# A change to a kernel

A Trainium2 kernel in raw Bass. Each change is traced through the code before it is run; then its result is given, and at the end why.

## The inputs

From the reference program:

~~~python
kernel_name = 'mk_seq_preln_d1_jaxref_r8_11cc29'
~~~

The reference program's inputs, by name, type and shape:

~~~text
L0_attn_x: float32 [4, 256, 512]
L0_attn_in_proj_w: float32 [18560, 512]
L0_attn_conv_w: float32 [10240, 1, 4]
L0_attn_conv_b: float32 [10240]
L0_attn_dt_bias: float32 [128]
L0_attn_A_log: float32 [128]
L0_attn_D: float32 [128]
L0_attn_norm_w: float32 [8192]
L0_attn_out_proj_w: float32 [512, 8192]
L0_ffn_w1: float32 [1792, 512]
L0_ffn_w1_scale: float32 [14, 4]
L0_ffn_w3: float32 [1792, 512]
L0_ffn_w3_scale: float32 [14, 4]
L0_ffn_w2: float32 [512, 1792]
L0_ffn_w2_scale: float32 [4, 14]
~~~

## The kernel

This version passes the check below. Parts that the changes do not touch are left out, as marked.

~~~python
from contextlib import ExitStack
import concourse.bass as bass
from concourse import mybir
F32 = mybir.dt.float32
F32R = mybir.dt.float32r
BF16 = mybir.dt.bfloat16
ALU = mybir.AluOpType
ACT = mybir.ActivationFunctionType
AX = mybir.AxisListType.X
P = 128
B, S, HID = 4, 256, 512
H, HD, N, G, K = 128, 64, 128, 8, 4
INTER = H * HD
TOK = B * S
HALF = TOK // 2
TT = TOK // P
KD = HID // P
TILES = INTER // P
TPG = TILES // G
PAR = K + 3
FF = 1792
FC = 256
NFC = FF // FC
QB = 128
FP8_MAX = 448.0
EPS = 1e-5
UNITS = 6
SLOT = [0, 1, 2, 3, 0, 1]
class Tally:
    def __init__(self, sem, start, step, window=0):
        self.sem, self.start, self.step, self.win = sem, start, step, window
    def at(self, g, j, n):
        return g * (TPG * self.step + self.win) + j * self.step + (self.start + n)
    def window(self, g, n):
        return g * (TPG * self.step + self.win) + (TPG * self.step + self.start + n)
def over_tiles(eng, step, window):
    with eng.Fori(0, G - 1) as g:
        with eng.Fori(0, TPG // 2) as p:
# ... lines 39 to 41 left out
    with eng.Fori(0, TPG // 2 - 1) as p:
        step(G - 1, 2 * p, 0, True, True)
        step(G - 1, 2 * p + 1, 1, True, True)
    step(G - 1, TPG - 2, 0, True, False)
    step(G - 1, TPG - 1, 1, False, False)
    window(G - 1, False)
def over_chunks(eng, chunk):
    with eng.Fori(0, NFC // 2) as p:
        chunk(2 * p, 0, True)
        chunk(2 * p + 1, 1, True)
# ... lines 52 to 58 stand in the diff
        def sem(name):
            return ctx.enter_context(nc.semaphore(name))
        xhi = sb("xhi", [P, KD, TOK], F32R)
        xlo = sb("xlo", [P, KD, TOK], F32R)
        gated = sb("gated", [P, TPG, TOK])
        resid = sb("resid", [P, TT, HID])
        wo_hi = sb("wo_hi", [P, TPG, HID], F32R)
        wo_lo = sb("wo_lo", [P, TPG, HID], F32R)
        wo_raw = sb("wo_raw", [P, HID])
        w_raw = sb("w_raw", [P, 2, HID])
        w_hi = sb("w_hi", [P, 2, 2, HID], F32R)
        w_lo = sb("w_lo", [P, 2, 2, HID], F32R)
        g_hi = sb("g_hi", [P, 2, 4, P], F32R)
        g_lo = sb("g_lo", [P, 2, 4, P], F32R)
        v = sb("v", [P, 2, HALF])
        hs = sb("hs", [P, 2, TOK])
        gate = sb("gate", [P, 2, TOK])
        xdt = sb("xdt", [P, TT, P])
# ... lines 77 to 84 stand in the diff
        ident = sb("ident", [P, P])
        upto = sb("upto", [P, P])
        after = sb("after", [P, P])
        ones = sb("ones", [P, 1])
        par_sb = sb("par_sb", [P, TILES, PAR])
        parbc_sb = sb("parbc_sb", [P, G, 2, K + 1])
        bias_bc = sb("bias_bc", [P, H])
        nega_bc = sb("nega_bc", [P, H])
        stats = sb("stats", [P, 2, 6])
        mv = sb("mv", [P, TT, 2])
        rstd = sb("rstd", [P, TT])
        minus_half = sb("minus_half", [P, TT])
        rg = sb("rg", [P, TT])
        qs = sb("qs", [P, 2, 4])
        qr = sb("qr", [P, 2, 4])
        flat = gated[:, :, :].rearrange("p a f -> p (a f)")
        xn = flat[:, 0:2 * HID].rearrange("p (a f) -> p a f", a=2)
        pre = [flat[:, i * TOK:(i + 1) * TOK] for i in range(TPG)]
# ... lines 103 to 106 left out
        rev, revrem = dte[:, 0:HALF], dte[:, HALF:TOK]
        r_part = flat[:, 4 * TOK:6 * TOK].bitcast(BF16)[:, 0:3 * TOK].rearrange("p (k f) -> p k f", k=3)
        neg_part = flat[:, 6 * TOK:8 * TOK].bitcast(BF16)[:, 0:3 * TOK].rearrange("p (k f) -> p k f", k=3)
        rev_part = pre[0].bitcast(BF16)[:, 0:3 * HALF].rearrange("p (k f) -> p k f", k=3)
        f_raw = [M[:, 0:2, :].rearrange("p a f -> p (a f)"), M[:, 2:4, :].rearrange("p a f -> p (a f)"),
                 cb[:, 0:2, :].rearrange("p a f -> p (a f)")]
        fh = flat[:, 3 * TOK:4 * TOK].rearrange("p (a f) -> p a f", a=4)
# ... lines 114 to 122 left out
        def bank(name):
            return ctx.enter_context(nc.psum_tensor(name, [P, HALF], F32))
        proj = [bank("proj0"), bank("proj1")]
        diff = [bank("diff0"), bank("diff1")]
        ybank = [bank("y0"), bank("y1")]
        trb = bank("trb")
        misc = bank("misc")
        xbank = proj + diff
        bc_banks = ((diff, proj), (proj, diff))
        s_x = [sem(f"x{t}_loaded") for t in range(TT)]
        s_par = sem("params_loaded")
        s_wdt = sem("wdt_loaded")
        s_ffs = sem("ffn_scales_loaded")
        s_const = sem("consts_made")
# ... lines 137 to 146 left out
        s_dtv = sem("dt_biased")
# ... lines 148 to 152 left out
        s_expa = sem("exp_a_log")
# ... lines 154 to 159 left out
        s_rows = sem("rows_stored")
        s_raw = [sem("w_raw0_loaded"), sem("w_raw1_loaded")]
        s_rowq = [sem("rows_even_loaded"), sem("rows_odd_loaded")]
        s_out = sem("out_stored")
        split = Tally(sem("w_split"), 6, 2, 2)
        upper = Tally(sem("w_upper"), 6, 2, 2)
        ready = Tally(sem("proj_ready"), 8, 4, 4)
        taken = Tally(sem("proj_taken"), 8, 4, 4)
        tap = Tally(sem("tap_done"), 6, 2, 4)
        convs = Tally(sem("conv_inner"), 12, 4, 8)
        tanh = Tally(sem("tanh_done"), 8, 4, 4)
        silu = Tally(sem("silu_done"), 6, 2, 4)
# ... lines 172 to 180 stand in the diff
        sqs = Tally(sem("squares_done"), 0, 2)
        sacc = Tally(sem("squares_added"), 2, 2)
        woraw = Tally(sem("wo_raw_loaded"), 0, 16)
        woscaled = Tally(sem("wo_scaled"), 0, 1)
        wohi = Tally(sem("wo_upper"), 0, 1)
        wolo = Tally(sem("wo_lower"), 1, 1)
        varr = Tally(sem("var_ready"), 0, 0, 1)
        rdone = Tally(sem("rms_done"), 0, 0, 2)
        rroot = Tally(sem("rms_root"), 0, 0, 1)
        zeroed = Tally(sem("squares_zeroed"), 1, 0, 1)
        ghi = Tally(sem("g_upper"), 1, 0, 16)
        glo = Tally(sem("g_lower"), 2, 0, 16)
        gused = Tally(sem("g_used"), 2, 0, 16)
        oadded = Tally(sem("out_added"), 2, 0, TT)
        cbr = Tally(sem("cb_ready"), 1, 0, 1)
        cbd = Tally(sem("cb_done"), 3, 0, 3)
# ... lines 197 to 211 left out
        def halves(t, h):
            return t[:, h * HALF:(h + 1) * HALF]
        def per_batch(ap):
            return ap.rearrange("p (b s) -> p b s", b=2)
        @block.sync
        def _(sp):
            for t in range(TT):
                sp.dma_start(resid[:, t, :], x[t * P:(t + 1) * P, :]).then_inc(s_x[t], 16)
                if t == 1:
                    sp.dma_start(wdt_raw, wdt).then_inc(s_wdt, 16)
                    sp.dma_start(bias_bc[:, :], dt_bias.partition_broadcast(P)).then_inc(s_par, 16)
                    sp.dma_start(nega_bc[:, :], a_log.partition_broadcast(P)).then_inc(s_par, 16)
            sp.dma_start(par_sb[:, :, :], par).then_inc(s_par, 16)
            sp.dma_start(parbc_sb[:, :, :, :], parbc).then_inc(s_par, 16)
            def load_pair(n, before):
                for i in range(2):
                    if before is not None:
                        sp.wait_ge(split.sem, before + (i - 1))
                    sp.dma_start(w_raw[:, i, :], win[n, i, :, :]).then_inc(s_raw[i], 16)
# ... lines 231 to 249 stand in the diff
                sp.dma_start(wo_raw[:, :], wout[TPG * g + j, :, :]).then_inc(woraw.sem, 16)
                if nxt:
                    sp.wait_ge(dready.sem, dready.at(g, j, 1))
                    load_rows(TPG * g + j + 1, 1 - par_)
                if nxt2:
                    load_pair(9 * g + j + 3, split.at(g, j, 0))
            def window(g, nxt):
                if nxt:
                    load_pair(9 * g + 11, split.window(g, 0))
            over_tiles(sp, step, window)
            sp.wait_ge(yready.sem, yready.window(G - 1, 0))
            sp.wait_ge(mdone.sem, mdone.window(G - 1, 0))
            def load_ffn(c, first):
                for w, src in enumerate((w1, w3, w2)):
                    if not first:
                        sp.wait_ge(f_hid, 3 * c + w - 2)
                        sp.wait_ge(f_lod, 3 * c + w - 2)
                    sp.dma_start(f_raw[w], src[c, :, :]).then_inc(f_ld[w], 16)
            sp.dma_start(s1_sb[:, :, :, :], s1.partition_broadcast(P)).then_inc(s_ffs, 16)
            sp.dma_start(s3_sb[:, :, :, :], s3.partition_broadcast(P)).then_inc(s_ffs, 16)
            sp.dma_start(s2_sb[:, :, :, :], s2.partition_broadcast(P)).then_inc(s_ffs, 16)
            load_ffn(0, True)
            with sp.Fori(1, NFC) as c:
                load_ffn(c, False)
            for t in range(TT):
                sp.wait_ge(f_acc, TT * (NFC - 1) + t + 3)
                sp.dma_start(out[t * P:(t + 1) * P, :], resid[:, t, :]).then_inc(s_out, 16)
            sp.wait_ge(s_out, 16 * TT)
        @block.gpsimd
        def _(pool):
            e = nc.gpsimd
            pool.sem_inc(gdone.sem, 2)
            pool.sem_inc(sacc.sem, 2)
            pool.sem_inc(glo.sem, 2)
            pool.sem_inc(wolo.sem, 1)
            e.memset(ident[:, :], 0.0).then_inc(s_const, 1)
            e.memset(upto[:, :], 1.0).then_inc(s_const, 1)
            e.memset(after[:, :], 1.0).then_inc(s_const, 1)
            e.memset(minus_half[:, :], -0.5).then_inc(s_const, 1)
            pool.wait_ge(s_const, 4)
            e.affine_select(out=ident[:, :], in_=ident[:, :], compare_op=ALU.not_equal, fill=1.0,
                            base=0, pattern=[[-1, P]], channel_multiplier=1).then_inc(s_const, 1)
            e.affine_select(out=upto[:, :], in_=upto[:, :], compare_op=ALU.is_ge, fill=0.0,
                            base=0, pattern=[[1, P]], channel_multiplier=-1).then_inc(s_const, 1)
            e.affine_select(out=after[:, :], in_=after[:, :], compare_op=ALU.is_gt, fill=0.0,
                            base=0, pattern=[[-1, P]], channel_multiplier=1).then_inc(s_const, 1)
            def roots(n, at, first, count):
                pool.wait_ge(n["var"], at)
                cols = slice(first, first + count)
# ... lines 299 to 306 stand in the diff
            e.tensor_tensor(wo_lo[:, 0, :], wdt_raw, wo_hi[:, 0, :].bitcast(F32), ALU.subtract)\
                .then_inc(s_wdt_split, 1)
# ... lines 309 to 317 left out
            wholes = ((acum, rem, r_part), (rev, revrem, rev_part))
# ... lines 319 to 326 left out
            def step(g, j, par_, nxt, nxt2):
# ... lines 328 to 330 left out
                e.tensor_tensor(wo_lo[:, bass.ds(j, 1), :].rearrange("p a f -> p (a f)"), wo_raw[:, :],
                                wo_hi[:, bass.ds(j, 1), :].rearrange("p a f -> p (a f)").bitcast(F32),
# ... lines 333 to 335 left out
                for h in range(2):
                    pool.wait_ge(ysum.sem, ysum.at(g, j, h + 1))
                    pool.wait_ge(taken.sem, taken.at(g, j, 0))
                    e.tensor_tensor(gated[:, bass.ds(j, 1), h * HALF:(h + 1) * HALF],
                                    hs[:, par_:par_ + 1, h * HALF:(h + 1) * HALF],
                                    gate[:, par_:par_ + 1, h * HALF:(h + 1) * HALF], ALU.mult)\
                        .then_inc(gdone.sem, 1)
                for h in range(2 if nxt else 0):
                    pool.wait_ge(gdone.sem, gdone.at(g, j, h + 1))
                    pool.wait_ge(sacc.sem, sacc.at(g, j, h - 1))
                    pool.sem_inc(s_held_p)
                    one = gated[:, bass.ds(j, 1), h * HALF:(h + 1) * HALF]
                    e.tensor_tensor(sq[:, h:h + 1, :], one, one, ALU.mult).then_inc(sqs.sem, 1)
# ... lines 349 to 354 left out
            def window(g, nxt):
                def lower(i):
                    t, kk = i // 2, i % 2
                    pool.wait_ge(ghi.sem, ghi.window(g, i + 1))
                    if i == 0:
                        pool.wait_ge(gdone.sem, gdone.window(g, 0))
                    pool.wait_ge(gused.sem, gused.window(g, i - 1))
                    e.tensor_tensor(g_lo[:, kk, :, :], gated[:, 4 * kk:4 * kk + 4, t * P:(t + 1) * P],
                                    g_hi[:, kk, :, :].bitcast(F32), ALU.subtract).then_inc(glo.sem, 1)
                for i in range(16):
                    lower(i)
                    if i == 3:
                        pool.wait_ge(rdone.sem, rdone.window(g, 1))
                        e.tensor_tensor(rg[:, :], rg[:, :], minus_half[:, :], ALU.pow).then_inc(rroot.sem, 1)
                    if i in (8, 10) and nxt:
                        split_piece(1, i // 10, split.window(g, 0))
                    if not nxt:
                        if i == 5:
                            pool.wait_ge(s_ffs, 48)
                        if i in (5, 9):
                            dequantise(0, i // 8)
                        if i in (7, 11):
                            ffn_lower(0, 0, i // 8)
                        if i >= 4 and i % 2 == 0:
                            roots(n2, i // 2 - 1, i // 2 - 2, 1)
                if not nxt:
                    for t in range(TT - 2, TT):
                        roots(n2, t + 1, t, 1)
            def dequantise(c, w):
                sc = (s1_sb, s3_sb, s2_sb)[w]
                pool.wait_ge(f_ld[w], 16 * c + 16)
                if w < 2:
                    raw = f_raw[w].rearrange("p (k n f) -> p n k f", k=KD, n=2)
                    scale = sc[:, bass.ds(c, 1), :, :].rearrange("p a n k -> p (a n) k")
                else:
                    raw = f_raw[w].rearrange("p (k n f) -> p k n f", k=2, n=4)
                    scale = sc[:, bass.ds(c, 1), :, :].rearrange("p a k n -> p (a k) n")
                shape = list(raw.shape)
                e.tensor_tensor(raw, raw, scale.unsqueeze(3).broadcast_to(shape), ALU.mult).then_inc(f_deq, 1)
# ... lines 394 to 403 left out
                    ffn_lower(c + 1, 1 - par_, w)
            over_chunks(pool, chunk)
# ... lines 406 to 412 stand in the diff
                e.copy(xhi[:, :, t * P:(t + 1) * P],
                       xbank[t % 4][:, :].rearrange("p (k f) -> p k f", k=KD)).then_inc(n["upper"], 1)
# ... lines 415 to 420 left out
            upper_pair(0, 0)
            for t in range(TT):
                x_upper(n1, t)
            upper_pair(1, 1)
            act.wait_ge(s_par, 64)
            e.activation(nega_bc[:, :], nega_bc[:, :], ACT.Exp).then_inc(s_expa, 1)
            for h in range(2):
                act.wait_ge(s_dtp, h + 1)
                e.copy(halves(dt_heads, h), ybank[h][:, :]).then_inc(s_dtc, 1)
            def tap3(h, weights, nready, vfree, banks=proj):
                act.wait_ge(ready.sem, nready)
                if vfree is not None:
                    act.wait_ge(silu.sem, vfree)
                act.wait_ge(s_halved, 2)
                act.sem_inc(s_held_a)
                e.activation(v[:, h, :], banks[h][:, :], ACT.Identity, bias=weights(K), scale=weights(K - 1))\
                    .then_inc(tap.sem, 1)
            def tile_weights(t):
                return lambda k: par_sb[:, bass.ds(t, 1), k:k + 1].rearrange("p a b -> p (a b)")
            def bc_weights(g, i):
                return lambda k: parbc_sb[:, bass.ds(g, 1), i, k:k + 1].rearrange("p a b -> p (a b)")
# ... lines 442 to 444 left out
            def gate_tanh(dst, h, nready):
                act.wait_ge(ready.sem, nready)
                e.activation(halves(dst, h), proj[h][:, :], ACT.Tanh, scale=0.5).then_inc(tanh.sem, 1)
# ... lines 448 to 450 left out
            act.wait_ge(s_dtv, 2)
            e.activation(dte, dtv, ACT.Abs).then_inc(s_abs, 1)
            act.wait_ge(s_abs, 1)
            e.activation(dtq, dte, ACT.Tanh, scale=0.5).then_inc(s_th, 1)
            act.wait_ge(s_th, 1)
            e.activation(dte, dte, ACT.Exp, scale=-1.0).then_inc(s_exp, 1)
# ... lines 457 to 474 left out
            e.copy(rev, misc[:, :]).then_inc(s_cumread, 1)
            act.wait_ge(s_cumread, 3)
            e.copy(r_part[:, 0, :], acum).then_inc(s_part[0], 1)
            e.copy(rev_part[:, 0, :], rev).then_inc(s_part[0], 1)
# ... lines 479 to 481 left out
            e.activation(neg_part[:, 0, :], r_part[:, 0, :], ACT.Copy, scale=-1.0).then_inc(s_part[0], 1)
# ... lines 483 to 485 left out
            e.copy(rev_part[:, 1, :], revrem).then_inc(s_part[1], 1)
# ... lines 487 to 490 left out
            e.activation(neg_part[:, 1, :], r_part[:, 1, :], ACT.Copy, scale=-1.0).then_inc(s_part[1], 1)
            hs_tanh(bc[:, 1, :], 0, 7)
            act.wait_ge(s_part[2], 2)
            e.activation(neg_part[:, 2, :], r_part[:, 2, :], ACT.Copy, scale=-1.0).then_inc(s_part[2], 1)
            hs_tanh(bc[:, 1, :], 1, 8)
            upper_pair(1, 2)
# ... lines 497 to 515 stand in the diff
                decay(2)
                decay(3)
                if nxt:
                    tap3(1, w, ready.at(g, j, 2), silu.at(g, j, 0))
                    act.wait_ge(gdone.sem, gdone.at(g, j, 0))
                    hs_tanh(hs[:, 1 - par_, :], 0, taken.at(g, j, 1))
# ... lines 522 to 528 stand in the diff
                act.wait_ge(woraw.sem, woraw.at(g, j, 16))
                act.wait_ge(gused.sem, gused.at(g, 0, 0))
                e.activation(wo_raw[:, :], wo_raw[:, :], ACT.Copy,
                             scale=par_sb[:, bass.ds(TPG * g + j, 1), K + 2:K + 3].rearrange("p a b -> p (a b)"))\
# ... lines 533 to 536 left out
                e.copy(wo_hi[:, bass.ds(j, 1), :].rearrange("p a f -> p (a f)"), wo_raw[:, :])\
                    .then_inc(wohi.sem, 1)
                if not nxt:
                    for h in range(2):
                        act.wait_ge(gdone.sem, gdone.at(g, j, h + 1))
                        act.wait_ge(sacc.sem, sacc.at(g, j, h - 1))
                        e.activation(sq[:, h:h + 1, :], gated[:, bass.ds(j, 1), h * HALF:(h + 1) * HALF],
                                     ACT.Square).then_inc(sqs.sem, 1)
            def window(g, nxt):
                def g_upper(i):
                    t, kk = i // 2, i % 2
                    if i == 0:
                        act.wait_ge(gdone.sem, gdone.window(g, 0))
                    act.wait_ge(gused.sem, gused.window(g, i - 1))
                    act.wait_ge(glo.sem, glo.window(g, i - 1))
                    e.copy(g_hi[:, kk, :, :], gated[:, 4 * kk:4 * kk + 4, t * P:(t + 1) * P]).then_inc(ghi.sem, 1)
                if nxt:
                    act.wait_ge(yready.sem, yready.window(g, 0))
                    bc_tile(g + 1, 0, ready.window(g, 0), taken.window(g, 0), silu.window(g, 0))
                g_upper(0)
                g_upper(1)
                if nxt:
                    bc_tile(g + 1, 1, ready.window(g, 0), taken.window(g, 0), silu.window(g, 0))
                for i in range(2, 16):
                    g_upper(i)
                    if i == 7 and nxt:
                        upper_pair(1, 9 * g + 11)
                    if not nxt:
                        if i in (6, 10):
                            weights_upper(0, 0, i // 8)
                        if i >= 7 and i % 2:
                            x_upper(n2, (i - 7) // 2)
                if not nxt:
                    for t in range(TT - 3, TT):
                        x_upper(n2, t)
# ... lines 572 to 578 left out
            def tanh_half(c, t):
                act.wait_ge(f_gu, TT * c + t + 1)
                act.wait_ge(f_guf, TT * c + t + 1)
                e.activation(fh[:, t % 2, :], proj[t % 2][:, 0:FC], ACT.Tanh, scale=0.5).then_inc(f_th, 1)
# ... lines 583 to 601 left out
        def _(pe):
# ... lines 603 to 608 left out
            pe.sem_inc(yready.sem, 1)
            pe.sem_inc(gused.sem, 2)
            pe.sem_inc(f_tr, 2)
            pe.sem_inc(f_y, 2)
            def turn_x(n, t, src):
# ... lines 614 to 616 left out
                for k in range(KD):
                    mm = e.transpose(xbank[t % 4][:, k * P:(k + 1) * P], src[:, k * P:(k + 1) * P], ident[:, :])
                mm.then_inc(n["turned"], 1)
            pe.wait_ge(s_const, 7)
# ... lines 621 to 623 left out
            for h in range(2):
                pe.wait_ge(n1["lower"], TT // 2 * (h + 1))
                for k in range(KD):
                    mm = three(ybank[h][:, :], wo_hi[:, 0, k * P:(k + 1) * P], wo_lo[:, 0, k * P:(k + 1) * P],
                               xhi[:, k, h * HALF:(h + 1) * HALF], xlo[:, k, h * HALF:(h + 1) * HALF],
                               k == 0, k == KD - 1)
                mm.then_inc(s_dtp, 1)
            def project(slot, piece, h, nsplit, nfree, banks=proj):
# ... lines 632 to 634 left out
                for k in range(KD):
                    mm = three(banks[h][:, :], w_hi[:, slot, piece, k * P:(k + 1) * P],
                               w_lo[:, slot, piece, k * P:(k + 1) * P],
                               xhi[:, k, h * HALF:(h + 1) * HALF], xlo[:, k, h * HALF:(h + 1) * HALF],
                               k == 0, k == KD - 1)
                mm.then_inc(ready.sem, 1)
# ... lines 641 to 645 left out
            dt_turned = (trb, misc)
            for h in range(2):
                pe.wait_ge(s_dtc, h + 1)
                for c in range(TT // 2):
                    first = h * HALF + c * P
                    mm = e.transpose(dt_turned[h][:, c * P:(c + 1) * P], dt_heads[:, first:first + P], ident[:, :])
                mm.then_inc(s_dtt, 1)
# ... lines 653 to 655 left out
            for c in range(TT):
                mm = e.matmul(ybank[c // 4][:, (c % 4) * P:(c % 4 + 1) * P], dta[:, c * P:(c + 1) * P],
                              upto[:, :], start=True, stop=True)
            mm.then_inc(s_cum, 1)
            for b in range(B):
                mm = e.matmul(misc[:, b * P:(b + 1) * P], dta[:, 2 * b * P:(2 * b + 1) * P],
                              after[:, :], start=True, stop=True)
            mm.then_inc(s_cum, 1)
            for n in range(CUM_AFTER + 1, 8):
                first_unit(n)
            def cbs(nsilu):
                pe.wait_ge(silu.sem, nsilu)
                for b in range(B):
                    first, second = 2 * b * P, (2 * b + 1) * P
                    cols = slice(b * P, (b + 1) * P)
                    e.matmul(diff[0][:, cols], bc[:, 0, first:first + P], bc[:, 1, first:first + P], start=True, stop=True)
                    e.matmul(diff[1][:, cols], bc[:, 0, first:first + P], bc[:, 1, second:second + P], start=True, stop=True)
                    mm = e.matmul(misc[:, cols], bc[:, 0, second:second + P], bc[:, 1, second:second + P], start=True, stop=True)
                mm.then_inc(cbr.sem, 1)
# ... lines 675 to 681 stand in the diff
                    pe.wait_ge(xdts.sem, xdts.at(g, j, h))
                    for c in range(4):
                        mm = e.transpose(trb[:, c * P:(c + 1) * P],
                                         t[:, h * HALF + c * P:h * HALF + (c + 1) * P], ident[:, :])
# ... lines 686 to 698 stand in the diff
                    pe.wait_ge(mdone.sem, mdone.at(g, j, 2))
                    pe.wait_ge(xdts.sem, xdts.at(g, j, 2))
                    pe.wait_ge(ysum.sem, ysum.at(g, j, 0))
                    pe.wait_ge(oadded.sem, oadded.at(g, 0, 0))
                    for b in range(B):
                        for head in range(2):
                            mm = e.matmul(ybank[b // 2][head * HD:(head + 1) * HD, (b % 2) * S:(b % 2) * S + P],
                                          xdt[:, 2 * b, head * HD:(head + 1) * HD],
                                          M[:, SLOT[head], b * P:(b + 1) * P], start=True, stop=True)
                    mm.then_inc(yready.sem, 1)
                def y_second():
                    pe.wait_ge(mdone.sem, mdone.at(g, j, 6))
                    for b in range(B):
                        for part in range(2):
                            for head in range(2):
                                mm = e.matmul(
                                    ybank[b // 2][head * HD:(head + 1) * HD, (b % 2) * S + P:(b % 2 + 1) * S],
                                    xdt[:, 2 * b + part, head * HD:(head + 1) * HD],
                                    M[:, SLOT[2 + 2 * part + head], b * P:(b + 1) * P],
                                    start=(part == 0), stop=(part == 1))
# ... lines 719 to 725 stand in the diff
                if nxt:
                    unit(0)
                turn(1)
# ... lines 729 to 738 left out
                y_second()
            def window(g, nxt):
# ... lines 741 to 750 stand in the diff
                mm.then_inc(varr.sem, 1)
                pe.wait_ge(wolo.sem, wolo.window(g, 0))
                pe.wait_ge(ysum.sem, ysum.window(g, 0))
                for i in range(16):
                    t, kk = i // 2, i % 2
                    pe.wait_ge(glo.sem, glo.window(g, i + 1))
                    if kk == 0 and t >= 2:
                        pe.wait_ge(oadded.sem, oadded.window(g, t - 1))
                    for k in range(4):
                        first, last = kk == 0 and k == 0, kk == 1 and k == 3
                        kt = 4 * kk + k
                        o = ybank[t % 2][:, :]
                        e.matmul(o, g_hi[:, kk, k, :], wo_hi[:, kt, :], start=first, stop=False)
                        e.matmul(o, g_hi[:, kk, k, :], wo_lo[:, kt, :], start=False, stop=False)
                        mm = e.matmul(o, g_lo[:, kk, k, :], wo_hi[:, kt, :], start=False, stop=last)
                    mm.then_inc(gused.sem, 1)
                    if i == 9 and nxt:
                        pe.wait_ge(rdone.sem, rdone.window(g, 1))
                        cbs(silu.window(g, 4))
                    if not nxt and kk and t >= 2:
                        turn_x(n2, t - 2, hs[:, t % 2, 0:HID])
                if not nxt:
                    for t in range(TT - 2, TT):
                        turn_x(n2, t, hs[:, t % 2, 0:HID])
            over_tiles(pe, step, window)
            pe.wait_ge(n2["lower"], TT)
            def gate_up(c, par_, t):
                pe.wait_ge(f_lod, 3 * c + 2)
                pe.wait_ge(f_guf, TT * c + t + 1)
                for w in range(2):
                    for k in range(KD):
                        mm = three(proj[t % 2][:, w * FC:(w + 1) * FC],
# ... lines 783 to 785 left out
                mm.then_inc(f_gu, 1)
            gate_up(0, 0, 0)
            def chunk(c, par_, nxt):
                def down(t):
# ... lines 790 to 792 left out
                    for k in range(2):
                        mm = three(ybank[t % 2][:, :], ht_hi[:, t % 2, k, :], ht_lo[:, t % 2, k, :],
                                   f_hi[par_][2][:, k * HID:(k + 1) * HID], f_lo[par_][2][:, k * HID:(k + 1) * HID],
                                   k == 0, k == 1)
                    mm.then_inc(f_y, 1)
                for t in range(TT):
# ... lines 799 to 806 left out
                    for k in range(2):
                        mm = e.transpose(diff[t % 2][:, k * P:(k + 1) * P], fh[:, 2 + t % 2, k * P:(k + 1) * P], ident[:, :])
                    mm.then_inc(f_tr, 1)
# ... lines 810 to 812 left out
        def _(dve):
            e = nc.vector
            links = [0]
            def link(ins):
# ... lines 817 to 822 stand in the diff
            dve.sem_inc(f_guf, 2)
            dve.sem_inc(f_htl, 2)
            dve.sem_inc(f_acc, 2)
# ... lines 826 to 828 left out
            def variances(n, nmv, first, count):
                dve.wait_ge(s_mv, nmv)
                cols = slice(first, first + count)
                e.tensor_scalar(rstd[:, cols], mv[:, cols, 1:2].rearrange("p t a -> p (t a)"), EPS, None, ALU.add)\
                    .then_inc(n["var"], 1)
            def normalise(dst, t):
                return e.tensor_scalar(dst, resid[:, t, :], mv[:, t, 0:1], rstd[:, t:t + 1],
                                       ALU.subtract, ALU.mult)
# ... lines 837 to 856 left out
            dve.wait_ge(s_par, 64)
            e.tensor_scalar(par_sb[:, :, 0:K + 1], par_sb[:, :, 0:K + 1], 0.5, None, ALU.mult).then_inc(s_halved, 1)
            e.tensor_scalar(parbc_sb[:, :, :, :], parbc_sb[:, :, :, :], 0.5, None, ALU.mult).then_inc(s_halved, 1)
            def conv_rest(h, weights, ntap, nconv, between=(), banks=proj):
                dve.wait_ge(tap.sem, ntap)
                dst, src = per_batch(v[:, h, :]), per_batch(banks[h][:, :])
                for d in range(1, K):
                    if d > 1:
                        dve.wait_ge(convs.sem, nconv + (d - 1))
                    e.scalar_tensor_tensor(dst[:, :, d:S], src[:, :, 0:S - d], weights(K - 1 - d),
                                           dst[:, :, d:S], ALU.mult, ALU.add)\
# ... lines 868 to 870 left out
            def tile_weights(t):
                return lambda k: par_sb[:, bass.ds(t, 1), k:k + 1].rearrange("p a b -> p (a b)")
            def bc_weights(g, i):
                return lambda k: parbc_sb[:, bass.ds(g, 1), i, k:k + 1].rearrange("p a b -> p (a b)")
            def hs_silu(dst, h, ntanh):
                dve.wait_ge(tanh.sem, ntanh)
                e.scalar_tensor_tensor(halves(dst, h), halves(dst, h), 1.0, v[:, h, :], ALU.add, ALU.mult)\
                    .then_inc(silu.sem, 1)
            def gate_silu(dst, h, ntanh):
                dve.wait_ge(tanh.sem, ntanh)
                e.scalar_tensor_tensor(halves(dst, h), halves(dst, h), 1.0, proj[h][:, :], ALU.add, ALU.mult)\
# ... lines 882 to 890 left out
            dt_turned = (trb, misc)
            for h in range(2):
                dve.wait_ge(s_dtt, h + 1)
                e.tensor_tensor(halves(dtv, h).rearrange("p (t f) -> p t f", t=4),
                                dt_turned[h][:, :].rearrange("p (t f) -> p t f", t=4),
                                bias_bc[:, :].unsqueeze(1).broadcast_to([P, 4, H]), ALU.add).then_inc(s_dtv, 1)
            conv_rest(1, w, 2, 2)
            dve.wait_ge(s_exp, 1)
            e.tensor_scalar(dtu, dte, 1.0, None, ALU.add).then_inc(s_u, 1)
            hs_silu(hs[:, 0, :], 0, 1)
            hs_silu(hs[:, 0, :], 1, 2)
            gate_silu(gate[:, 0, :], 0, 3)
            dve.wait_ge(s_u, 1)
            link(e.scalar_tensor_tensor(dte, dtu, -1.0, dte, ALU.add, ALU.subtract))
            link(e.scalar_tensor_tensor(dtq, dtq, 1.0, dte, ALU.add, ALU.mult))
            dve.wait_ge(s_ln, 1)
            link(e.scalar_tensor_tensor(dtq, dtq, -0.5, dtl, ALU.mult, ALU.add))
            link(e.scalar_tensor_tensor(dtq, dtv, 0.0, dtq, ALU.max, ALU.add))
            dt_flat = dt[:, :, :].rearrange("p t f -> p (t f)")
            link(e.tensor_scalar(dt_flat, dtq, 100.0, 0.0, ALU.min, ALU.max))
            dve.wait_ge(s_expa, 1)
            e.scalar_tensor_tensor(dta.rearrange("p (t f) -> p t f", t=TT), dt[:, :, :], -1.0,
                                   nega_bc[:, :].unsqueeze(1).broadcast_to([P, TT, H]), ALU.mult, ALU.mult)\
                .then_inc(s_dta, 1)
            gate_silu(gate[:, 0, :], 1, 4)
            bc_tile(0, 0, 2, 4, 4, bc_banks[0][0])
            bc_tile(0, 1, 2, 4, 4, bc_banks[0][1])
            def cbs_kept(ncb):
                dve.wait_ge(cbr.sem, ncb)
                mask = upto[:, :].unsqueeze(1).broadcast_to([P, B, P])
                for kind, src in enumerate((diff[0], diff[1], misc)):
                    if kind == 1:
                        ins = e.tensor_copy(cb[:, kind, :], src[:, :])
                    else:
                        ins = e.tensor_tensor(cb[:, kind, :].rearrange("p (b f) -> p b f", b=B),
                                              src[:, :].rearrange("p (b f) -> p b f", b=B), mask, ALU.mult)
                    ins.then_inc(cbd.sem, 1)
            cbs_kept(1)
            def step(g, j, par_, nxt, nxt2):
                t = TPG * g + j
                y = hs[:, par_, :]
                def times_dt(h):
                    dve.wait_ge(turned.sem, turned.at(g, j, h + 1))
                    if h == 0:
                        dve.wait_ge(yready.sem, yready.at(g, j, 0))
                    src = trb[:, :].rearrange("p (c a f) -> p c a f", c=4, a=2)
                    dst = xdt[:, 4 * h:4 * h + 4, :].rearrange("p c (a f) -> p c a f", a=2)
# ... lines 938 to 951 stand in the diff
                weigh(1)
                times_dt(1)
# ... lines 954 to 968 left out
                for h in range(2):
                    dve.wait_ge(yready.sem, yready.at(g, j, h + 2))
                    e.scalar_tensor_tensor(halves(y, h), halves(y, h), own(K + 1), ybank[h][:, :],
                                           ALU.mult, ALU.add).then_inc(ysum.sem, 1)
            def window(g, nxt):
                if nxt:
                    for i in range(2):
                        bc_tile(g + 1, i, tap.window(g, 0), convs.window(g, 0), tanh.window(g, 0),
                                bc_banks[1][i])
                dve.wait_ge(varr.sem, varr.window(g, 1))
                e.tensor_scalar(rg[:, :], misc[:, 0:TT], 1.0 / (4 * TPG * P), EPS, ALU.mult, ALU.add)\
                    .then_inc(rdone.sem, 1)
                e.memset(sqacc[:, :], 0.0).then_inc(zeroed.sem, 1)
                dve.wait_ge(rroot.sem, rroot.window(g, 1))
                e.tensor_scalar(rg[:, :], rg[:, :], 0.5, None, ALU.mult).then_inc(rdone.sem, 1)
                dve.wait_ge(rdone.sem, rdone.window(g, 2))
                for t in range(TT):
                    dve.wait_ge(gused.sem, gused.window(g, 2 * t + 2))
                    dve.wait_ge(oadded.sem, oadded.window(g, t - 1))
                    e.scalar_tensor_tensor(resid[:, t, :], ybank[t % 2][:, :], rg[:, t:t + 1], resid[:, t, :],
                                           ALU.mult, ALU.add).then_inc(oadded.sem, 1)
                    if t == 3 and nxt:
                        cbs_kept(cbr.window(g, 1))
                    if not nxt:
                        dve.wait_ge(oadded.sem, oadded.window(g, t + 1))
                        moments(t)
                        variances(n2, TT + t + 1, t, 1)
                        if t == 0:
                            dve.wait_ge(gdone.sem, gdone.window(g, 0))
                        else:
                            second_norm(t - 1)
                        if t >= 3:
                            x_lower(n2, t - 3)
                if not nxt:
                    second_norm(TT - 1)
                    for t in range(TT - 3, TT):
                        x_lower(n2, t)
# ... lines 1006 to 1012 left out
            def quantise(t, buf, blocks, link):
# ... lines 1014 to 1018 left out
                scale = q.unsqueeze(2).broadcast_to([P, blocks, QB])
# ... lines 1020 to 1041 left out
            def chunk(c, par_, nxt):
# ... lines 1043 to 1046 left out
                def add_y(t):
                    dve.wait_ge(f_y, TT * c + t + 3)
                    dve.wait_ge(f_acc, TT * c + t + 2)
                    e.tensor_tensor(resid[:, t, :], resid[:, t, :], ybank[t % 2][:, :], ALU.add).then_inc(f_acc, 1)
# ... lines 1051 to 1101 left out
~~~

## The check

Each version is built for the chip and then run in the instruction-level simulator with its race detector on. The run must end, and the outputs must be finite and agree with the reference within bounds. A version can fail by a data race, a semaphore race, a deadlock, NaN or inf, wrong values, a read of memory that it has not written, or a refusal by the build. The simulator fills memory that was never written with NaN and refuses most reads of bytes that still belong to an earlier tile.

## Change 1, to the kernel above

~~~diff
--- before.py
+++ after.py
@@ -52,7 +52,7 @@
     chunk(NFC - 1, 0, False)
 def mamba_ffn(nc, x, win, wdt, par, parbc, dt_bias, a_log, wout, w1, w3, w2, s1, s3, s2, out):
     rows_r = nc.dram_tensor("rows_r", (3, H, TOK), BF16, kind="Internal").ap()
-    rows_l = nc.dram_tensor("rows_l", (3, H, 3 * HALF), BF16, kind="Internal").ap()
+    rows_l = nc.dram_tensor("rows_l", (3, B, H, 3, P), BF16, kind="Internal").ap()
     with ExitStack() as ctx:
         def sb(name, shape, dt=F32):
             return ctx.enter_context(nc.sbuf_tensor(name, shape, dt))
@@ -77,8 +77,8 @@
         M = sb("M", [P, 4, HALF])
         bc = M[:, :, :].rearrange("p (a u) f -> p a (u f)", a=2)
         cb = sb("cb", [P, 3, HALF])
-        row_r = sb("row_r", [64, 2, TOK], BF16)
-        row_l = sb("row_l", [64, 2, 3 * HALF], BF16)
+        row_r = sb("row_r", [P, 2, 2, TOK], BF16)
+        row_l = sb("row_l", [P, 2, 2, 3 * P], BF16)
         sq = sb("sq", [P, 2, HALF])
         sqacc = sb("sqacc", [P, TOK])
         dt = sb("dt", [P, TT, H])
@@ -172,9 +172,8 @@
         turned = Tally(sem("hs_transposed"), 0, 2)
         xdts = Tally(sem("xdt_done"), 1, 2)
         dready = Tally(sem("diff_ready"), 0, UNITS)
-        dtaken = Tally(sem("diff_taken"), 2, UNITS)
-        edone = Tally(sem("exp_done"), 0, 4)
-        mdone = Tally(sem("decay_done"), 0, UNITS)
+        edone = Tally(sem("exp_done"), 0, UNITS)
+        mdone = Tally(sem("decay_done"), 2, UNITS)
         yready = Tally(sem("y_ready"), 1, 3)
         ysum = Tally(sem("y_summed"), 2, 2)
         gdone = Tally(sem("gated_done"), 2, 2)
@@ -231,19 +230,22 @@
             for n in range(3):
                 load_pair(n, 2 * n if n else None)
             def load_rows(t, par_):
-                o = 32 * par_
-                sp.dma_start(row_r[o:o + 3, :, :], rows_r[:, bass.ds(2 * t, 2), :]).then_inc(s_rowq[par_], 16)
-                sp.dma_start(row_l[o + 3:o + 6, :, :], rows_l[:, bass.ds(2 * t, 2), :]).then_inc(s_rowq[par_], 16)
+                sp.dma_start(row_r[0:3, par_, :, :], rows_r[:, bass.ds(2 * t, 2), :]).then_inc(s_rowq[par_], 16)
+                for k in range(3):
+                    sp.dma_start(row_l[3 + 4 * k:7 + 4 * k, par_, :, :].rearrange("b h f -> b (h f)"),
+                                 rows_l[k, :, bass.ds(2 * t, 2), :, :].rearrange("b h q f -> b (h q f)"))\
+                        .then_inc(s_rowq[par_], 16)
             for k in range(3):
                 sp.wait_ge(s_part[k], 3)
                 sp.dma_start(rows_r[k, :, :], r_part[:, k, :]).then_inc(s_rows, 16)
-                sp.dma_start(rows_l[k, :, HALF:2 * HALF], rev_part[:, k, :]).then_inc(s_rows, 16)
+                sp.dma_start(rows_l[k, :, :, 1, :].rearrange("b h l -> h b l"),
+                             rev_part[:, k, :].rearrange("h (b l) -> h b l", b=B)).then_inc(s_rows, 16)
                 for z in range(2):
-                    sp.dma_start(rows_l[k, :, 2 * z * HALF:(2 * z + 1) * HALF].rearrange("h (b l) -> h b l", b=B),
+                    sp.dma_start(rows_l[k, :, :, 2 * z, :].rearrange("b h l -> h b l"),
                                  neg_part[:, k, :].rearrange("h (b z l) -> h z b l", z=2, b=B)[:, z, :, :])\
                         .then_inc(s_rows, 16)
             sp.wait_ge(s_rows, 16 * 12)
-            sp.wait_ge(s_const, 9)
+            sp.wait_ge(s_const, 13)
             load_rows(0, 0)
             def step(g, j, par_, nxt, nxt2):
                 sp.wait_ge(wolo.sem, wolo.at(g, j, 0))
@@ -299,8 +301,15 @@
                 e.tensor_tensor(rstd[:, cols], rstd[:, cols], minus_half[:, cols], ALU.pow).then_inc(n["rstd"], 1)
             roots(n1, 1, 0, TT // 2)
             roots(n1, 2, TT // 2, TT // 2)
-            e.memset(row_r[:, :, :], 1.0).then_inc(s_const, 1)
-            e.memset(row_l[:, :, :], 1.0).then_inc(s_const, 1)
+            e.memset(row_r[:, :, :, :], 0.0).then_inc(s_const, 1)
+            e.memset(row_l[:, :, :, :], 0.0).then_inc(s_const, 1)
+            pool.wait_ge(s_const, 9)
+            e.memset(row_l[0:3, :, :, :], 1.0).then_inc(s_const, 1)
+            columns = row_r[:, :, :, :].rearrange("p a h (b f) -> p (a h) b f", b=B)
+            for k in range(3):
+                pool.wait_ge(s_const, 10 + k)
+                e.affine_select(out=columns, in_=columns, compare_op=ALU.not_equal, fill=1.0, base=-3 - 4 * k,
+                                pattern=[[0, 4], [-1, B], [0, S]], channel_multiplier=1).then_inc(s_const, 1)
             e.memset(ones[:, :], 1.0).then_inc(s_const, 1)
             e.memset(sqacc[:, :], 0.0).then_inc(zeroed.sem, 1)
             pool.wait_ge(s_wdt_split, 1)
@@ -406,7 +415,6 @@
         @block.scalar
         def _(act):
             e = nc.scalar
-            act.sem_inc(dtaken.sem, 2)
             act.sem_inc(ghi.sem, 1)
             def x_upper(n, t):
                 act.wait_ge(n["turned"], t + 1)
@@ -497,19 +505,9 @@
             def step(g, j, par_, nxt, nxt2):
                 def decay(q):
                     act.wait_ge(dready.sem, dready.at(g, j, q + 1))
-                    e.activation(M[:, SLOT[q], :], diff[q % 2][:, :], ACT.Exp).then_inc(dtaken.sem, 1)
-                def decays(q):
-                    for n in (q, q + 1):
-                        act.wait_ge(dready.sem, dready.at(g, j, n + 1))
-                        if n == q:
-                            act.wait_ge(yready.sem, yready.at(g, j, 0 if q == 0 else 1))
-                        e.activation(M[:, SLOT[n], :], diff[n % 2][:, :], ACT.Relu, scale=-1.0)\
-                            .then_inc(dtaken.sem, 1)
-                    for n in (q, q + 1):
-                        act.wait_ge(dtaken.sem, dtaken.at(g, j, n + 1))
-                        e.activation(M[:, SLOT[n], :], M[:, SLOT[n], :], ACT.Exp, scale=-1.0)\
-                            .then_inc(edone.sem, 1)
-                decays(0)
+                    e.activation(diff[q % 2][:, :], diff[q % 2][:, :], ACT.Exp).then_inc(edone.sem, 1)
+                decay(0)
+                decay(1)
                 w = tile_weights(TPG * g + j + 1)
                 if nxt:
                     tap3(0, w, ready.at(g, j, 1), silu.at(g, j, -1))
@@ -522,7 +520,8 @@
                 if nxt2:
                     act.wait_ge(ready.sem, ready.at(g, j, 0))
                     upper_pair(par_, 9 * g + j + 3)
-                decays(4)
+                decay(4)
+                decay(5)
                 if nxt:
                     hs_tanh(hs[:, 1 - par_, :], 1, taken.at(g, j, 2))
                     gate_tanh(gate[:, 1 - par_, :], 0, ready.at(g, j, 3))
@@ -675,7 +674,6 @@
             pe.wait_ge(s_cumread, 3)
             cbs(6)
             def step(g, j, par_, nxt, nxt2):
-                o = 32 * par_
                 t = hs[:, par_, :]
                 def turn(h):
                     pe.wait_ge(silu.sem, silu.at(g, j, h - 1) if par_ else silu.at(g, j, 0))
@@ -686,13 +684,11 @@
                     mm.then_inc(turned.sem, 1)
                 def exponents(q):
                     kind, head = q // 2, q % 2
-                    pe.wait_ge(dtaken.sem, dtaken.at(g, j, q - 1))
-                    for b in range(B):
-                        lc = (2 * b + (kind > 0)) * P
-                        mm = e.matmul(diff[q % 2][:, b * P:(b + 1) * P],
-                                      row_l[o:o + 6, head, kind * HALF + b * P:kind * HALF + (b + 1) * P],
-                                      row_r[o:o + 6, head, lc:lc + P], start=True, stop=True)
-                    mm.then_inc(dready.sem, 1)
+                    pe.wait_ge(mdone.sem, mdone.at(g, j, q - 1))
+                    at_l = row_r[:, par_, head, :].rearrange("p (b z l) -> p z b l", b=B, z=2)[:, int(kind > 0), :, :]
+                    e.matmul(diff[q % 2][:, :].rearrange("p (b l) -> p b l", b=B),
+                             row_l[:, par_, head, kind * P:(kind + 1) * P], at_l,
+                             start=True, stop=True).then_inc(dready.sem, 1)
                 def unit(n):
                     project(1 - par_, n // 2, n % 2, split.at(g, j, n // 2 - 1), taken.at(g, j, n - 1))
                 def y_first():
@@ -719,7 +715,7 @@
                         if b % 2:
                             mm.then_inc(yready.sem, 1)
                 turn(0)
-                pe.wait_ge(s_rowq[par_], (TPG * 16) * g + 16 * j + (32 - 16 * par_))
+                pe.wait_ge(s_rowq[par_], (TPG * 32) * g + 32 * j + (64 - 32 * par_))
                 pe.wait_ge(cbd.sem, cbd.at(g, 0, 0))
                 exponents(0)
                 exponents(1)
@@ -741,10 +737,10 @@
                 if nxt:
                     for n in range(4):
                         if n == 2:
-                            pe.wait_ge(dtaken.sem, dtaken.window(g, 0))
+                            pe.wait_ge(mdone.sem, mdone.window(g, 0))
                         project(1, n // 2, n % 2, split.window(g, n // 2 - 1), taken.window(g, min(n - 1, 0)),
                                 bc_banks[1][n // 2])
-                pe.wait_ge(s_const, 10)
+                pe.wait_ge(s_const, 14)
                 pe.wait_ge(sacc.sem, sacc.window(g, 0))
                 for t in range(TT):
                     mm = e.matmul(misc[:, t:t + 1], sqacc[:, t * P:(t + 1) * P], ones[:, :], start=True, stop=True)
@@ -817,6 +813,7 @@
                 ins.then_inc(s_dve, 1)
                 links[0] += 1
                 dve.wait_ge(s_dve, links[0])
+            dve.sem_inc(mdone.sem, 2)
             dve.sem_inc(xdts.sem, 1)
             dve.sem_inc(ysum.sem, 2)
             dve.sem_inc(oadded.sem, 2)
@@ -938,14 +935,13 @@
                     scale = dt[:, 4 * h:4 * h + 4, bass.ds(2 * t, 2)].unsqueeze(3).broadcast_to([P, 4, 2, HD])
                     e.tensor_tensor(dst, src, scale, ALU.mult).then_inc(xdts.sem, 1)
                 def weigh(q):
-                    if q // 2 == 1:
-                        dve.wait_ge(dtaken.sem, dtaken.at(g, j, q + 1))
-                    else:
-                        dve.wait_ge(edone.sem, edone.at(g, j, q + 1 if q < 2 else q - 1))
+                    dve.wait_ge(edone.sem, edone.at(g, j, q + 1))
                     if q == 0:
                         dve.wait_ge(cbd.sem, cbd.at(g, 0, 0))
-                    e.tensor_tensor(M[:, SLOT[q], :], M[:, SLOT[q], :], cb[:, q // 2, :], ALU.mult)\
-                        .then_inc(mdone.sem, 1)
+                    if q == 4:
+                        dve.wait_ge(yready.sem, yready.at(g, j, 1))
+                    e.scalar_tensor_tensor(M[:, SLOT[q], :], diff[q % 2][:, :], 1.0, cb[:, q // 2, :],
+                                           ALU.min, ALU.mult).then_inc(mdone.sem, 1)
                 w = tile_weights(t + 1)
                 times_dt(0)
                 weigh(0)
~~~

### Trace

1. Hunks in order.
- `rows_l` becomes (3, B, H, 3, P).
- `row_r` becomes [P,2,2,TOK] and `row_l` becomes [P,2,2,3*P], both BF16.
- `dtaken` goes; `edone` gets step 6; `mdone` gets start 2.
- `load_rows` issues four DMAs, the `rows_l` stores are re-indexed, and sp waits for `s_const` 13.
- Pool zeroes both row buffers, writes ones in partitions 0:3, and runs three affine_selects.
- ACT drops its `dtaken` seed. Relu and Exp into M become an in-place Exp in `diff`.
- PE `exponents` is one matmul behind `mdone`. The row wait becomes 256g+32j+(64-32·par), the window wait moves to `mdone`, and `s_const` goes to 14.
- DVE seeds `mdone` by 2, and `weigh` reads `diff` with min and mult.

2. Space. Rows before: 4096+6144 = 10240 B. Rows after: 8192+3072 = 11264 B, so +1024. Printed `sb` calls in bytes:
- xhi, xlo 32768; gated 32768; resid 16384; wo_hi, wo_lo 32768; wo_raw 2048; w_raw 4096. Sum 120832.
- w_hi, w_lo 16384; g pair 8192; v 4096; hs, gate 16384; xdt 4096; M 8192; cb 6144. Sum 184320.
- rows 11264; sq 4096; sqacc 4096; dt 4096; three masks 1536; ones 4; par_sb 1792; parbc_sb 320; bias and nega 1024; small tiles 272. Sum 212820.

The Trainium skill's SBUF page gives about 208 KiB usable, 212992 B. Rounding `ones` and `stats` up to 32 B units adds 44, giving 212864. That fits by 128 B. The definitions of `s1_sb`, `s2_sb` and `s3_sb` are left out. Their loads come after `yready` and `mdone` window waits, which is consistent with views of dead buffers but does not prove it. This stays a risk.

3. Is the exponent algebra right? `row_l[0:3]` is 1 against the three parts of r in `row_r[0:3]`. The affine value is p-3-4k-b and zero takes fill 1.0, so partition 3+4k+b is 1 exactly in the columns of batch b. The stationary rows 3+4k..6+4k hold part k for b = 0..3. For k=2 this ends at partition 14. Partitions 15 to 127 are zero in both. The sum is r[b,l] plus part[b,m], as the old per-batch matmuls gave.

4. Are the kinds kept? Kind 0 is z=0 of `neg_part`, kind 1 is `rev_part`, kind 2 is z=1. `at_l` picks z=0 for kind 0 and z=1 otherwise, matching the old `lc`. The output is [P,4,128], 512 fp32, one bank. The operands are bf16 with 128 stationary columns. Legal.

5. DMA shapes. A load takes b × (2·3·128) = 4×768 into [4, 768]. The h, q and f strides 384, 128, 1 merge. The stores are h × b × l on both sides. `s_rows` still receives 3·4 increments of 16, so `16 * 12` holds.

6. Row counts. A load is 64. At g=0, j=0 the wait is 64; j=1, par 1, 32+32 = 64; j=2 gives 128. At g=1, j=0, four even loads came before: 256+64 = 320. At g=7, j=7: 1792+224+32 = 2048 = 32·64. Exact.

7. May a load overwrite rows being read? Loading 1-par waits for `dready.at(g, j, 1)`, the first exponent of tile j. The Trainium skill's TensorE page says MATMULs complete in program order, so tile j-1 has finished with that half.

8. `s_const`. Seven, then two memsets make 9; the ones rows 10; three selects 13; `ones` 14. Pool waits 9, then 10, 11, 12 before in-place selects, so no Pool core reads ahead of a full completion. sp waits 13 before touching `row_r[0:3]`. PE reaches the initialised rows through sp's wait and the row DMAs' semaphore.

9. Reuse of `diff`. With T tiles done, `mdone` stands at 6T+2 when all are weighed. `exponents(0)` waits 6T+1, which is weigh(4) of the previous tile, the last reader of `diff[0]`. `exponents(1)` waits 6T+2, weigh(5). `exponents(2)` waits 6T+3, weigh(0). Each matches its bank. ACT waits for `dready` and DVE for `edone.at(q+1)`, so PE, ACT and DVE take a bank in turn.

10. Reuse of M. The old `yready` waits sat on ACT. Weigh(0) follows `times_dt(0)`, which waits `yready.at(g, j, 0)`, covering slots 0 to 3 of the previous tile. Weigh(4) and weigh(5) reuse slots 0 and 1 behind the new `yready.at(g, j, 1)`. `y_first` waits for `mdone.at(2)`, two weighs, under the new start. The bc writes into M come after `yready.window(g, 0)`.

11. Does a cycle arise? Exponents(2) needs weigh(0), which needs turn(0), `exponents(0)` and decay(0), all earlier. Weigh(4) needs `y_first`, which needs weigh(1) and `times_dt(1)`, fed by turn(1). The middle orders on PE and DVE (729 to 738, 954 to 968) are left out, so the places of weigh(2) and exponents(4) cannot be checked. The printed lines show no cycle.

12. Window. Project n=2 writes `diff` after `mdone.window(g, 0)`. Later `cbs` comes after silu, and next-group exponents wait for `cbd`. At the tail `turn_x` writes `diff` after PE waited `mdone.at(g, j, 6)` in `y_second`. Closed.

13. Values. Old: exp(-relu(-x)) = exp(min(x,0)). New: min(exp(x),1), the same in real numbers. In the masked triangle x is positive and may pass 88, so Exp may give inf in PSUM. `ALU.min` with 1.0 brings it to 1 before the multiply by `cb`, zero there, so no inf·0 reaches M. Outputs stay finite. Whether an intermediate inf occurs depends on inputs that are not printed, and whether it is refused is not shown; the check names outputs.

14. Operands of weigh: one PSUM input, one SBUF input, SBUF output. ACT writes fp32 to PSUM. Both legal.

15. Weighing. Counts, banks and algebra close. The riskiest new access is DVE reading `diff[q % 2]` before PE's reuse, closed by `pe.wait_ge(mdone.sem, mdone.at(g, j, q - 1))`. What remains is a transient inf in the masked half, then the narrow space margin. The forecast is a pass, with E as the main alternative.

Verdict before the run: it passes the check (chance of passing: 60 in 100).

### Result

The version was refused by the build.

~~~text
AssertionError: ran out of SBUF while allocating tensor qr (dt.float32[128, 2, 4]); need 32B, have 0B (base=229344, top=229344)
  line 1095, in kernel: mamba_ffn(nc, *args)
  line 99, in mamba_ffn: qr = sb("qr", [P, 2, 4])
  line 58, in sb: return ctx.enter_context(nc.sbuf_tensor(name, shape, dt))
~~~

## Trying a fix

The message says that `qr`, 32 B, finds 0 B free: base and top both stand at 229344. The change set it off by widening the row buffers. Before, `row_r` was 2·1024·2 = 4096 B and `row_l` 2·1536·2 = 6144 B, together 10240. Now `row_r` takes 2·2·1024·2 = 8192 and `row_l` 2·2·384·2 = 3072, together 11264, so 1024 B more. Step 2 counted this but trusted a margin of 128 B that does not exist. The repair must free at least 32 B, safely 1024 in case left-out lines allocate after `qr`. Only 15 rows per parity carry data, so parity can return to partitions 0 and 32. The folded matmul stays, and no buffer with unseen aliases is borrowed. Fills, selects, loads, operands and `s_const` counts follow.

~~~diff
--- before.py
+++ after.py
@@ -78,6 +78,6 @@
         bc = M[:, :, :].rearrange("p (a u) f -> p a (u f)", a=2)
         cb = sb("cb", [P, 3, HALF])
-        row_r = sb("row_r", [P, 2, 2, TOK], BF16)
-        row_l = sb("row_l", [P, 2, 2, 3 * P], BF16)
+        row_r = sb("row_r", [64, 2, TOK], BF16)
+        row_l = sb("row_l", [64, 2, 3 * P], BF16)
         sq = sb("sq", [P, 2, HALF])
         sqacc = sb("sqacc", [P, TOK])
@@ -231,7 +231,8 @@
                 load_pair(n, 2 * n if n else None)
             def load_rows(t, par_):
-                sp.dma_start(row_r[0:3, par_, :, :], rows_r[:, bass.ds(2 * t, 2), :]).then_inc(s_rowq[par_], 16)
+                o = 32 * par_
+                sp.dma_start(row_r[o:o + 3, :, :], rows_r[:, bass.ds(2 * t, 2), :]).then_inc(s_rowq[par_], 16)
                 for k in range(3):
-                    sp.dma_start(row_l[3 + 4 * k:7 + 4 * k, par_, :, :].rearrange("b h f -> b (h f)"),
+                    sp.dma_start(row_l[o + 3 + 4 * k:o + 7 + 4 * k, :, :].rearrange("b h f -> b (h f)"),
                                  rows_l[k, :, bass.ds(2 * t, 2), :, :].rearrange("b h q f -> b (h q f)"))\
                         .then_inc(s_rowq[par_], 16)
@@ -246,5 +247,5 @@
                         .then_inc(s_rows, 16)
             sp.wait_ge(s_rows, 16 * 12)
-            sp.wait_ge(s_const, 13)
+            sp.wait_ge(s_const, 17)
             load_rows(0, 0)
             def step(g, j, par_, nxt, nxt2):
@@ -302,13 +303,15 @@
             roots(n1, 1, 0, TT // 2)
             roots(n1, 2, TT // 2, TT // 2)
-            e.memset(row_r[:, :, :, :], 0.0).then_inc(s_const, 1)
-            e.memset(row_l[:, :, :, :], 0.0).then_inc(s_const, 1)
+            e.memset(row_r[:, :, :], 0.0).then_inc(s_const, 1)
+            e.memset(row_l[:, :, :], 0.0).then_inc(s_const, 1)
             pool.wait_ge(s_const, 9)
-            e.memset(row_l[0:3, :, :, :], 1.0).then_inc(s_const, 1)
-            columns = row_r[:, :, :, :].rearrange("p a h (b f) -> p (a h) b f", b=B)
-            for k in range(3):
-                pool.wait_ge(s_const, 10 + k)
-                e.affine_select(out=columns, in_=columns, compare_op=ALU.not_equal, fill=1.0, base=-3 - 4 * k,
-                                pattern=[[0, 4], [-1, B], [0, S]], channel_multiplier=1).then_inc(s_const, 1)
+            e.memset(row_l[0:3, :, :], 1.0).then_inc(s_const, 1)
+            e.memset(row_l[32:35, :, :], 1.0).then_inc(s_const, 1)
+            columns = row_r[:, :, :].rearrange("p h (b f) -> p h b f", b=B)
+            for n in range(6):
+                pool.wait_ge(s_const, 11 + n)
+                e.affine_select(out=columns, in_=columns, compare_op=ALU.not_equal, fill=1.0,
+                                base=-3 - 4 * (n % 3) - 32 * (n // 3),
+                                pattern=[[0, 2], [-1, B], [0, S]], channel_multiplier=1).then_inc(s_const, 1)
             e.memset(ones[:, :], 1.0).then_inc(s_const, 1)
             e.memset(sqacc[:, :], 0.0).then_inc(zeroed.sem, 1)
@@ -686,7 +689,8 @@
                     kind, head = q // 2, q % 2
                     pe.wait_ge(mdone.sem, mdone.at(g, j, q - 1))
-                    at_l = row_r[:, par_, head, :].rearrange("p (b z l) -> p z b l", b=B, z=2)[:, int(kind > 0), :, :]
+                    o = 32 * par_
+                    at_l = row_r[o:o + 32, head, :].rearrange("p (b z l) -> p z b l", b=B, z=2)[:, int(kind > 0), :, :]
                     e.matmul(diff[q % 2][:, :].rearrange("p (b l) -> p b l", b=B),
-                             row_l[:, par_, head, kind * P:(kind + 1) * P], at_l,
+                             row_l[o:o + 32, head, kind * P:(kind + 1) * P], at_l,
                              start=True, stop=True).then_inc(dready.sem, 1)
                 def unit(n):
@@ -741,5 +745,5 @@
                         project(1, n // 2, n % 2, split.window(g, n // 2 - 1), taken.window(g, min(n - 1, 0)),
                                 bc_banks[1][n // 2])
-                pe.wait_ge(s_const, 14)
+                pe.wait_ge(s_const, 18)
                 pe.wait_ge(sacc.sem, sacc.window(g, 0))
                 for t in range(TT):
~~~

The rows now take 4096 + 1536 = 5632 B, 4608 below the passing kernel, so allocation should end. `s_const` runs 9 after the zero fills, 11 after the ones rows, 17 after six selects, 18 after `ones`. Parities occupy disjoint partitions, as before, and each load still adds 64. The untried parts remain: the strided moving operand, the left-out order of weighs and exponents, and a possible transient inf from Exp. A pass is more likely than not. Chance of passing: 68 in 100.

The patched version produced NaN or inf.

~~~text
NonfiniteError: dt.float32@diff0_set:[[512, 128], [1, 512]]_acted has 9038 nonfinite elements, 13.7908935546875%
~~~

### A second try, on top of the first

The first fault is gone: allocation ends, and one that it hid now shows. ACT left 9038 nonfinite elements in `diff0`, 13.79% of 128·512 = 65536, and the simulator refuses them there. The tile is named but the value kind is not; step 13's overflow is the likely one. `decay` now applies Exp straight to `diff[q % 2]`. In kinds 0 and 2 the masked triangle has positive exponents, and above about 88 fp32 Exp gives inf. `ALU.min` in `weigh` acts one instruction too late. The passing kernel clamped these kinds with Relu at scale -1 before Exp at scale -1, and left only kind 1 raw. The clamp must therefore precede Exp. Doing it in place keeps Exp in PSUM and the fused `weigh`; a completion semaphore must order Relu before Exp.

~~~diff
--- before.py
+++ after.py
@@ -173,4 +173,5 @@
         xdts = Tally(sem("xdt_done"), 1, 2)
         dready = Tally(sem("diff_ready"), 0, UNITS)
+        clamped = Tally(sem("exponent_clamped"), 0, 4)
         edone = Tally(sem("exp_done"), 0, UNITS)
         mdone = Tally(sem("decay_done"), 2, UNITS)
@@ -509,5 +510,12 @@
                 def decay(q):
                     act.wait_ge(dready.sem, dready.at(g, j, q + 1))
-                    e.activation(diff[q % 2][:, :], diff[q % 2][:, :], ACT.Exp).then_inc(edone.sem, 1)
+                    if q // 2 == 1:
+                        e.activation(diff[q % 2][:, :], diff[q % 2][:, :], ACT.Exp).then_inc(edone.sem, 1)
+                    else:
+                        e.activation(diff[q % 2][:, :], diff[q % 2][:, :], ACT.Relu, scale=-1.0)\
+                            .then_inc(clamped.sem, 1)
+                        act.wait_ge(clamped.sem, clamped.at(g, j, q + 1 if q < 2 else q - 1))
+                        e.activation(diff[q % 2][:, :], diff[q % 2][:, :], ACT.Exp, scale=-1.0)\
+                            .then_inc(edone.sem, 1)
                 decay(0)
                 decay(1)
~~~

Relu gives max(-x, 0), so Exp at scale -1 stays at or below 1 in kinds 0 and 2. Kind 1 keeps the raw Exp that the passing kernel also used. `clamped` gains 4 a tile, at q = 0, 1, 4, 5, and its waits ask for 1, 2, 3, 4. `edone` still gains six, so the DVE and PE waits hold. A left-out order of weighs, or a race not reached before, could still fail the run. Chance of passing: 82 in 100.

The patched version passed the check.

The run passes in the simulator; the patched version was not run on a chip. It confirms both edits together: parity on partitions 0 and 32, and the clamp before Exp. Both faults are cured for the check. Given up are the full-height row operands and the single ACT pass for kinds 0 and 2. Relu could instead write M, as the passing kernel did, with its `yready` waits.

## Why change 1 failed

The builder places `sb(...)` tensors in order between a bottom and a top of its own, and each must fit whole in what is left. The exact limit comes from the message; the Trainium skill's SBUF page gives only about 208 KiB usable on trn2. Before the change 992 B were left after `qr`, if the rounding to 32 B is right.

The second rule is the simulator's: a nonfinite result of an ACT activation is refused where the activation writes it, even if a later `ALU.min` would bound it. Relu at scale -1 ahead of Exp had kept every exponential of kinds 0 and 2 at or below 1.

On a chip. The build refuses this version, so no program exists and nothing reaches a chip.

The trace in hindsight. Step 2 went wrong. Its sum of 212864 B is right, but "That fits by 128 B" treats "about 208 KiB" as an exact 212992 B. Nothing checked what else the builder reserves. The message shows the top 32 B below 224 KiB, and the arithmetic implies 128 B more at the bottom beyond the 16 KiB scratch, 160 B in all.

The printed sizes already showed a total within 128 B of an approximate limit after 1024 B of growth. That supports a forecast of refusal at least as well as a pass. Step 2 then moved its doubt to `s1_sb`, `s2_sb` and `s3_sb`, and step 15 ranked the narrow margin below the transient inf.

Step 13 gives one old formula for all kinds, but the old kernel applied Exp to kind 1 without a clamp. The new `min` keeps its values only where the exponent of kind 1 is at most 0, which the step did not check. Step 13 named the possible inf in `diff` and left open whether it is refused. The first try's run stopped on nonfinite elements in that bank, so once space was found this risk decided the result. The patched version clamps kinds 0 and 2 before Exp, and no nonfinite value was reported.

To carry over. When a change enlarges SBUF tensors and the rounded total comes within a few hundred bytes of about 208 KiB, treat that figure as approximate: the builder may hold back a little more, and a margin of 128 B is no evidence of a fit. When a clamp moves from before an Exp to after it, expect the intermediate itself to be checked, not the output alone.
